# A change to a kernel

A Trainium2 kernel in raw Bass. Each change is traced through the code before it is run; then its result is given, and at the end why.

## The inputs

From the reference program:

~~~python
kernel_name = 'mk_flamingo_gated_d2_seqx_r8_aa52e5'
~~~

The reference program's inputs, by name, type and shape:

~~~text
x: float32 [32, 128, 128]
ctx_1024: float32 [32, 77, 128]
mask_BxSxS2_ik1: int32 [32, 128, 77]
mask_BxS2_bf0: bool [32, 77]
g_xattn: float32 [2]
g_ffn: float32 [2]
L0_xattn_Wq: float32 [128, 128]
L0_xattn_bq: float32 [128]
L0_xattn_Wk: float32 [128, 128]
L0_xattn_bk: float32 [128]
L0_xattn_Wv: float32 [128, 128]
L0_xattn_bv: float32 [128]
L0_xattn_ln_gamma: float32 [128]
L0_xattn_ln_beta: float32 [128]
L0_ffn_up: float32 [8, 256, 128]
L0_ffn_gate: float32 [8, 256, 128]
L0_ffn_down: float32 [8, 128, 256]
L0_ffn_router: float32 [8, 128]
L0_ffn_w_up_s: float32 [256, 128]
L0_ffn_w_gate_s: float32 [256, 128]
L0_ffn_w_down_s: float32 [128, 256]
L1_xattn_Wq: float32 [128, 128]
L1_xattn_bq: float32 [128]
L1_xattn_Wk: float32 [128, 128]
L1_xattn_bk: float32 [128]
L1_xattn_Wv: float32 [128, 128]
L1_xattn_bv: float32 [128]
L1_xattn_Wo: float32 [128, 128]
L1_xattn_bo: float32 [128]
L1_xattn_logit_scale: float32 [16]
L1_xattn_bias_table: float32 [257, 16]
L1_ffn_tile_sigs: float32 [8, 128]
L1_ffn_W: float32 [8, 128, 128]
L1_ffn_b: float32 [8, 128]
~~~

## The kernel

This version passes the check below. Parts that the changes do not touch are left out, as marked.

~~~python
from contextlib import ExitStack
import concourse.bass as bass
import numpy as np
from concourse import mybir
F32 = mybir.dt.float32
BF16 = mybir.dt.bfloat16
I32 = mybir.dt.int32
U32 = mybir.dt.uint32
U8 = mybir.dt.uint8
ALU = mybir.AluOpType
# ... lines 11 to 16 stand in the diff
NH, HD = 16, 8
# ... lines 18 to 28 stand in the diff
NEG = -3.0e38
PADDED = -(2.0 ** 100)
C_IDENT = 0
C_TRI = C_IDENT + 128
C_HEAD = C_TRI + 128
C_RANK = C_HEAD + HG
C_SEG = C_RANK + E
C_TILE = C_SEG + E * B
C_ROW = C_TILE + NTILE
C_SPARE = C_ROW + B
C_END = C_SPARE + 4
def constants():
    c = np.zeros((128, C_END), np.float32)
    p = np.arange(128)
    c[:, C_IDENT:C_TRI] = np.eye(128)
    c[:, C_TRI:C_HEAD] = p[:, None] < p[None, :]
    c[:, C_HEAD:C_RANK] = p[:, None] // HD % HG == np.arange(HG)[None, :]
    c[:, C_RANK:C_SEG] = E - np.arange(E)
    c[:, C_SEG:C_TILE] = np.arange(E * B) % B != 0
    c[:, C_TILE:C_ROW] = 128 * np.arange(NTILE)
    c[:, C_ROW:C_SPARE] = SPARE + 128 * np.arange(B)[None, :] + p[:, None]
    r = 4 * p[:, None] + np.arange(4)[None, :]
    c[:, C_SPARE:C_END] = r % SPARE
    return c
def wait(eng, sem, value):
    if isinstance(value, int) and value <= 0:
        return
    eng.wait_ge(sem, value)
def apart(eng, started):
    eng.wait_ge(started, 1)
def pipeline(eng, n, stages, ways=2, begin=None):
    first = min(lag for _, lag in stages)
    stages = [(stage, lag - first) for stage, lag in stages]
    span = max(lag for _, lag in stages)
    head = -(-(span + ways) // ways)
    tail = -(-(n + span) // ways)
    def turn(i):
        if begin:
            begin(i)
        for u in range(ways):
            for stage, lag in stages:
                item = ways * i + u - lag
                if isinstance(item, int) and not 0 <= item < n:
                    continue
                stage(item, (u - lag) % ways)
    for i in range(head):
        turn(i)
    with eng.Fori(head, n // ways) as i:
        turn(i)
    for i in range(n // ways, tail):
        turn(i)
def landed(eng, sems, item, way):
    eng.wait_ge(sems[way], 16 // len(sems) * (item - way) + 16)
def free(eng, sems, item, way):
    if not (isinstance(item, int) and item < len(sems)):
        eng.wait_ge(sems[way], 16 // len(sems) * (item - way))
def phase(f):
    def run(nc, *rest):
        with ExitStack() as own:
            def sb(name, shape, dt=F32):
                return own.enter_context(nc.sbuf_tensor(name, shape, dt))
            f(nc, sb, *rest)
    return run
def build(nc, a, out):
    with ExitStack() as ctx:
        def sb(name, shape, dt=F32):
            return ctx.enter_context(nc.sbuf_tensor(name, shape, dt))
        def sem(name):
            return ctx.enter_context(nc.semaphore(name))
        def sems(stem, names):
            return {n: sem(f"{stem}_{n}") for n in names.split()}
        banks = ctx.enter_context(nc.psum_tensor("bank", [128, 8, 512], F32))
        bank = [banks[:, i, :] for i in range(8)]
        sorted_x = nc.dram_tensor("sorted_x", (SLOTS, D + 1), F32).ap()
        routed = nc.dram_tensor("routed", (SPARE + B * S, D), F32).ap()
        wide_qk = nc.dram_tensor("wide_qk", (NH, S, SK), F32).ap()
        X = sb("X", [128, B, D])
        LG = sb("LG", [128, B, E])
        XN = sb("XN", [128, B, D + 1])
        XNT = sb("XNT", [128, B, S])
# ... lines 109 to 113 left out
        var0 = sb("var0", [128, B])
        rstd0 = sb("rstd0", [128, B])
        cst = sb("cst", [128, C_END])
        ident = cst[:, C_IDENT:C_TRI]
        tri = cst[:, C_TRI:C_HEAD]
        headmask = cst[:, C_HEAD:C_RANK]
        rankrow = cst[:, C_RANK:C_SEG]
        segments = cst[:, C_SEG:C_TILE]
        tilestart = cst[0:1, C_TILE:C_ROW]
        ones = sb("ones", [128, 128])
        onesb = sb("onesb", [128, 128], BF16)
        zeros = sb("zeros", [128, PAIR])
        blank = sb("blank", [128, 4, D + 1])
        power = sb("power", [128, B])
        eps = sb("eps", [128, 1])
        minus = sb("minus", [128, 1])
        gates = sb("gates", [128, 4])
        tg = sb("tg", [128, 4])
        wqT = sb("wqT", [128, D])
        wkT = sb("wkT", [128, D])
        wqk = sb("wqk", [128, D])
        cols = sb("cols", [128, 8])
        m0 = sb("m0", [128, 1])
        uq = sb("uq", [128, 1])
        c0 = sb("c0", [1, 1])
# ... lines 139 to 146 left out
        router = sb("router", [128, E])
        qscale = sb("qscale", [128, 1])
        qbias = sb("qbias", [128, 1])
        wgs = sb("wgs", [128, H])
        wus = sb("wus", [128, H])
        wds = sb("wds", [128, HC, D])
        wgu = sb("wgu", [128, E, 2 * H])
        wdn = sb("wdn", [128, E, HC * D])
        sgn = sb("sgn", [128, T])
        w2 = sb("w2", [128, T, D])
        b2 = sb("b2", [T, D])
        biasQ = sb("biasQ", [128, NH, SK])
# ... lines 159 to 165 stand in the diff
        s_zero = sem("s_zero")
        s_set = sem("s_set")
        s_pe0 = sem("s_pe0")
        s_act0 = sem("s_act0")
        s_dve0 = sem("s_dve0")
        s_pool0 = sem("s_pool0")
        s_stat = sem("s_stat")
        s_var = sem("s_var")
        s_window = sem("s_window")
        s_bias = sem("s_bias")
        padRi = sb("padRi", [1, B * SK], U8)
        row = lambda v: v.rearrange("(o n) -> o n", o=1)
        column = lambda v: v.rearrange("(n o) -> n o", o=1)
        early = [
# ... lines 180 to 183 left out
            (gates[:, 0:2], row(a["g_xattn"]).to_broadcast([128, 2])),
            (gates[:, 2:4], row(a["g_ffn"]).to_broadcast([128, 2])),
            (wv01[:, 0:D], a["wv0"]), (wv01[:, D:2 * D], a["wv1"]),
            (bv01[:, 0:D], row(a["bv0"]).to_broadcast([SK, D])),
            (bv01[:, D:2 * D], row(a["bv1"]).to_broadcast([SK, D])),
            (gain[:, :], row(a["gamma"]).to_broadcast([128, D])),
            (shift[:, :], row(a["beta"]).to_broadcast([128, D])),
            (wk1[:, :], a["wk1"]), (router[:, :], a["router"]), (cst[:, :], a["cst"]),
        ]
        late = [
            (bo1[:, :], row(a["bo1"]).to_broadcast([128, D])),
# ... lines 195 to 197 left out
            (padRi[:, :], row(a["pad"])),
# ... lines 199 to 202 left out
        with nc.Block() as block:
            @block.sync
            def _(sp):
                for q in range(4):
                    sp.dma_start(X[:, QB * q:QB * q + QB, :],
                                 a["x"][QB * q:QB * q + QB].rearrange("b s d -> s b d")).then_inc(s_x[q], 16)
                sp.wait_ge(s_w, 16 * len(early))
                sp.dma_start(wide_qk, bass.AP(tensor=a["table"].tensor, offset=128,
                                              ap=[[a["table"].shape[1], NH], [-1, 128], [1, SK]])).then_inc(s_window, 16)
                for dst, src in late:
                    sp.dma_start(dst, src).then_inc(s_late, 16)
            @block.gpsimd
            def _(pool):
                nc.gpsimd.memset(padR[:, :, :], 0.0)
                for q in range(4):
                    k = slice(QB * q, QB * q + QB)
# ... lines 219 to 221 left out
                    nc.gpsimd.tensor_tensor(nb0[:, k], nmean0[:, k], rstd0[:, k], ALU.mult).then_inc(s_pool0, 1)
            @block.scalar
            def _(act):
# ... lines 225 to 230 left out
                nc.scalar.activation(wqk[:, :], bank[0][:, 0:D], ACT.Copy).then_inc(s_act0, 1)
                nc.scalar.activation(m0[:, :], bank[0][:, D:D + 1], ACT.Copy, scale=D ** -0.5).then_inc(s_act0, 1)
                nc.scalar.activation(uq[:, :], bank[0][:, D + 1:D + 2], ACT.Copy).then_inc(s_act0, 1)
                nc.scalar.activation(c0[:, :], bank[0][0:1, D + 2:D + 3], ACT.Copy, scale=D ** -0.5).then_inc(s_act0, 1)
            @block.tensor
            def _(pe):
                pe.wait_ge(s_w, 16 * len(early))
                nc.tensor.matmul(bank[0][:, 0:D], wkT[:, :], wqT[:, :], start=True, stop=True)
                nc.tensor.matmul(bank[0][:, D:D + 1], wqT[:, :], cols[:, 1:2], start=True, stop=True)
# ... lines 240 to 243 left out
            def _(dve):
                nc.vector.memset(blank[:, :, :], 0.0).then_inc(s_set, 1)
# ... lines 246 to 252 left out
                def then(ins):
                    step[0] += 1
                    ins.then_inc(s_stat, 1)
                    dve.wait_ge(s_stat, step[0])
                for q in range(4):
# ... lines 258 to 264 left out
                    then(nc.vector.tensor_tensor(var, me, mo, ALU.subtract))
                    then(nc.vector.scalar_tensor_tensor(out=var, in0=var, scalar=D / 4.0, in1=var,
                                                        op0=ALU.mult, op1=ALU.mult))
                    then(nc.vector.tensor_tensor(mean, stats0[:, k, 2], stats0[:, k, 5], ALU.add))
                    then(nc.vector.tensor_tensor(var, var, mean, ALU.add))
                    then(nc.vector.tensor_tensor(mean, me, mo, ALU.add))
                    then(nc.vector.tensor_scalar(mean, mean, -0.5, None, ALU.mult))
                    nc.vector.tensor_scalar(var, var, 1.0 / D, EPS, ALU.mult, ALU.add).then_inc(s_var, 1)
                dve.wait_ge(s_w, 16 * len(early))
                dve.wait_ge(s_set, 1)
                nc.vector.tensor_copy(blank[:, :, D], cst[:, C_SPARE:C_END])
                dve.wait_ge(s_act0, 2)
                for t in (gain, shift):
                    nc.vector.tensor_scalar(t[:, :], t[:, :], tg[:, 0:1], None, ALU.mult)
                nc.vector.tensor_scalar(qscale[:, :], qscale[:, :], 4.0, HD ** -0.5, ALU.min, ALU.mult).then_inc(s_dve0, 1)
                dve.wait_ge(s_dve0, 1)
                nc.vector.tensor_tensor(qbias[:, :], cols[:, 2:3], qscale[:, :], ALU.mult)
                rows = cst[:, C_ROW:C_SPARE].rearrange("p (b o) -> p b o", o=1)
                nc.vector.tensor_copy(XN[:, :, D:D + 1], rows).then_inc(s_dve0, 1)
        attend_0(nc, sem, sems, bank, a, locals())
        feed_forward_0(nc, sem, sems, bank, locals())
        attend_1(nc, sem, sems, bank, out, locals())
@phase
def attend_0(nc, sb, sem, sems, bank, a, m):
    X, XN, XNT, K1T, V1, LG = (m[k] for k in ("X", "XN", "XNT", "K1T", "V1", "LG"))
    nb0, rstd0, power, ident, ones, zeros = (m[k] for k in ("nb0", "rstd0", "power", "ident", "ones", "zeros"))
    wqk, m0, uq, c0, wk1, cols = (m[k] for k in ("wqk", "m0", "uq", "c0", "wk1", "cols"))
    wv01, bv01, gain, shift, router = (m[k] for k in ("wv01", "bv01", "gain", "shift", "router"))
    started, eps, nmax, sorted_x = m["s_set"], m["eps"], m["nmax"], m["sorted_x"]
    tg, wo1, bo1, w2, b2, wds, wdn = (m[k] for k in ("tg", "wo1", "bo1", "w2", "b2", "wds", "wdn"))
    two = range(2)
    PK = PAIR * SK
    ctxT = [sb(f"ctxT{u}", [128, PK]) for u in two]
    mask = [sb(f"mask{u}", [128, PAIR, SK], I32) for u in two]
# ... lines 299 to 303 left out
    xnT = [sb(f"xnT{u}", [128, PAIR, S]) for u in two]
    sm = [sb(f"sm{u}", [128, PAIR, SK]) for u in two]
    P = [sb(f"P{u}", [128, PAIR, SK]) for u in two]
    PT = [sb(f"PT{u}", [SK, PAIR, S]) for u in two]
# ... lines 308 to 319 left out
    xn1T = [sb(f"xn1T{u}", [128, PAIR, S]) for u in two]
    mr = [sb(f"mr{u}", [128, PAIR]) for u in two]
    nb1 = [sb(f"nb1{u}", [128, PAIR]) for u in two]
    bXT, bS, bPT, bU, bV, bMK, bT2, bLG = bank
    U = bU[:, 0:PAIR * (D + 1)].rearrange("p (b d) -> p b d", b=PAIR)
    s = sems("a", "set kv_v kv_m vev mev mb xn xT xnT sc sm mx ex pT pTs u ust umv ves vru t1 xb x1 "
                  "xst xmv vx r1 mr nb xn1 xn1c xT2 xT2s lg lgs uvr")
    l_ctx = [sem(f"a_ctx{u}") for u in two]
    l_mask = [sem(f"a_mask{u}") for u in two]
    with nc.Block() as block:
        @block.sync
        def _(sp):
            def load(g, u):
                wait(sp, s["kv_m"], g - 1)
                sp.dma_start(ctxT[u][:, :], a["ctxT"][:, bass.ds(g, 1), :].rearrange("p g k -> p (g k)")).then_inc(l_ctx[u], 16)
                wait(sp, s["mb"], g - 1)
                sp.dma_start(mask[u][:, :, :], a["mask"][:, bass.ds(PAIR * g, PAIR), :]).then_inc(l_mask[u], 16)
            def weights(g, u):
                for dst, src in ((m["wgu"], a["wgu"]), (m["wdn"], a["wdn"])):
                    parts = lambda v: v.rearrange("p e h -> p (e h)").rearrange("p (g h) -> p g h", g=NG)
                    sp.dma_start(parts(dst[:, :, :])[:, bass.ds(g, 1), :], parts(src)[:, bass.ds(g, 1), :]).then_inc(m["s_late"], 16)
            pipeline(sp, NG, [(load, 0), (weights, 0)])
            for q in range(SLOTS // 512):
                sp.dma_start(sorted_x[512 * q:512 * q + 512].rearrange("(p r) d -> p (r d)", p=128),
                             m["blank"][:, :, :].rearrange("p r d -> p (r d)")).then_inc(m["s_zero"], 16)
            sp.wait_ge(m["s_window"], 16)
            sp.dma_start(m["biasQ"][:, :, :], m["wide_qk"].rearrange("h q k -> q h k")).then_inc(m["s_bias"], 16)
        @block.tensor
        def _(pe):
            def norm_T(g, u):
                pe.wait_ge(s["xn"], g + 1)
                wait(pe, s["xnT"], g)
                for b in range(PAIR):
                    last = nc.tensor.transpose(bXT[:, b * 128:b * 128 + 128], xn[u][:, b, :], ident)
                last.then_inc(s["xT"], 1)
            def project(g, u):
                landed(pe, l_ctx, g, u)
                if isinstance(g, int) and g == 0:
# ... lines 358 to 377 left out
            def probs_T(g, u):
                pe.wait_ge(s["ex"], g + 1)
                wait(pe, s["pTs"], g)
                for b in range(PAIR):
                    last = nc.tensor.transpose(bPT[0:SK, b * 128:b * 128 + 128], P[u][:, b, :], ident)
# ... lines 383 to 390 left out
            def norm1_T(g, u):
                pe.wait_ge(s["xn1"], g + 1)
                wait(pe, s["xT2s"], g)
                for b in range(PAIR):
                    last = nc.tensor.transpose(bT2[:, b * 128:b * 128 + 128], xn1[u][:, b, :], ident)
                last.then_inc(s["xT2"], 1)
            def logits(g, u):
                pe.wait_ge(s["xT2s"], g + 1)
                wait(pe, s["lgs"], g)
                for b in range(PAIR):
                    last = nc.tensor.matmul(bLG[:, b * E:b * E + E], xn1T[u][:, b, :], router[:, :], start=True, stop=True)
                last.then_inc(s["lg"], 1)
            pipeline(pe, NG, [
                (project, 1), (norm_T, 0), (logits, 6), (probs_T, 2), (norm1_T, 5), (scores, 1), (weigh, 2)])
        @block.scalar
        def _(act):
            def exps(g, u):
                act.wait_ge(s["mx"], g + 1)
                wait(act, s["pT"], g - 1)
                for b in range(PAIR):
                    last = nc.scalar.activation(P[u][:, b, :], sm[u][:, b, :], ACT.Exp, bias=nmax[:, bass.ds(PAIR * g + b, 1)])
                last.then_inc(s["ex"], 1)
            def norm_T(g, u):
                act.wait_ge(s["xT"], g + 1)
                wait(act, s["sc"], g - 1)
                nc.scalar.activation(xnT[u][:, :, :].rearrange("p b s -> p (b s)"), bXT[:, 0:PAIR * S],
                                     ACT.Copy).then_inc(s["xnT"], 1)
            def probs_T(g, u):
                act.wait_ge(s["pT"], g + 1)
                wait(act, s["u"], g - 1)
                nc.scalar.activation(PT[u][:, :, :].rearrange("p b s -> p (b s)"), bPT[0:SK, 0:PAIR * S],
                                     ACT.Copy).then_inc(s["pTs"], 1)
# ... lines 423 to 430 left out
            def norm1_T(g, u):
# ... lines 432 to 435 left out
                nc.scalar.activation(XNT[:, bass.ds(PAIR * g, PAIR), :], src, ACT.Copy).then_inc(s["xT2s"], 1)
            def logits(g, u):
                act.wait_ge(s["lg"], g + 1)
                nc.scalar.activation(LG[:, bass.ds(PAIR * g, PAIR), :], bLG[:, 0:PAIR * E].rearrange("p (b e) -> p b e", b=PAIR),
                                     ACT.Copy).then_inc(s["lgs"], 1)
            def norm(g, u):
                wait(act, s["xT"], g - 1)
# ... lines 443 to 459 left out
        def _(dve):
# ... lines 461 to 463 left out
            def mask_bias(g, u):
                landed(dve, l_mask, g, u)
                wait(dve, s["sm"], g - 1)
                nc.vector.tensor_scalar(mbias[u][:, :, :], mask[u][:, :, :], 0.0, NEG, ALU.is_equal,
                                        ALU.mult).then_inc(s["mb"], 1)
            def masked(g, u):
# ... lines 470 to 475 left out
                nc.vector.tensor_reduce(nmax[:, bass.ds(PAIR * g, PAIR)], sm[u][:, :, :], AX.X, ALU.max, negate=True).then_inc(s["mx"], 1)
# ... lines 477 to 485 left out
            def attend_stats(g, u):
# ... lines 487 to 492 left out
                nc.vector.tensor_scalar(es[u][:, :], U[:, :, D], EPS ** 0.5, None, ALU.mult)
# ... lines 494 to 499 left out
                for b in range(PAIR):
                    last = nc.vector.scalar_tensor_tensor(out=t1[u][:, b, :], in0=U[:, b, 0:D], scalar=mv[u][:, b, 0:1],
                                                          in1=gain[:, :], op0=ALU.subtract, op1=ALU.mult)
                last.then_inc(s["t1"], 1)
            def residual(g, u):
# ... lines 505 to 508 left out
                for b in range(PAIR):
                    last = nc.vector.scalar_tensor_tensor(out=X[:, bass.ds(PAIR * g + b, 1), :], in0=t1[u][:, b:b + 1, :],
                                                          scalar=ru[u][:, b:b + 1], in1=xb[u][:, b:b + 1, :],
                                                          op0=ALU.mult, op1=ALU.add)
# ... lines 513 to 515 left out
                for b in range(PAIR):
                    last = nc.vector.bn_stats(st1[u][:, b, :], X[:, bass.ds(PAIR * g + b, 1), :])
# ... lines 518 to 523 left out
            pipeline(dve, NG, [
                (values, 1), (residual, 3), (masked, 1), (attend_stats, 2), (mask_bias, 0)])
            dve.wait_ge(m["s_late"], 16 * m["n_late"])
            for t, g in ((wds, 2), (wdn, 2), (wo1, 1), (bo1, 1), (w2, 3)):
                nc.vector.tensor_scalar(t[:], t[:], tg[:, g:g + 1], None, ALU.mult)
            nc.vector.tensor_scalar(b2[:, :], b2[:, :], tg[0:T, 3:4], None, ALU.mult)
            nc.vector.tensor_scalar(m["padR"][0:1, :, :].rearrange("p b k -> p (b k)"), m["padRi"][:, :], PADDED, None, ALU.mult)
        @block.gpsimd
        def _(pool):
            def shifted(g, u):
                wait(pool, s["x1"], g - 1)
                nc.gpsimd.tensor_tensor(xb[u][:, :, :], X[:, bass.ds(PAIR * g, PAIR), :],
                                        shift[:, :].rearrange("p (o d) -> p o d", o=1).to_broadcast([128, PAIR, D]),
                                        ALU.add).then_inc(s["xb"], 1)
            def inv_std1(g, u):
# ... lines 539 to 544 left out
                nc.gpsimd.tensor_tensor(mr[u][:, :], mv1[u][:, :, 0], r1[u][:, :], ALU.mult).then_inc(s["mr"], 1)
                pool.wait_ge(s["mr"], g + 1)
                nc.gpsimd.tensor_tensor(nb1[u][:, :], zeros[:, 0:PAIR], mr[u][:, :], ALU.subtract).then_inc(s["nb"], 1)
            def keep(g, u):
                pool.wait_ge(s["xn1"], g + 1)
                nc.gpsimd.tensor_copy(XN[:, bass.ds(PAIR * g, PAIR), 0:D], xn1[u][:, :, :]).then_inc(s["xn1c"], 1)
            def inv_std0(g, u):
                pool.wait_ge(s["umv"], g + 1)
                wait(pool, s["x1"], g - 1)
                nc.gpsimd.tensor_tensor(vr[u][:, :], es[u][:, :], es[u][:, :], ALU.mult).then_inc(s["ves"], 1)
                pool.wait_ge(s["ves"], g + 1)
                nc.gpsimd.tensor_tensor(vr[u][:, :], vr[u][:, :], mv[u][:, :, 1], ALU.add).then_inc(s["uvr"], 1)
                pool.wait_ge(s["uvr"], g + 1)
                nc.gpsimd.tensor_tensor(ru[u][:, :], vr[u][:, :], power[:, 0:PAIR], ALU.pow).then_inc(s["vru"], 1)
            pipeline(pool, NG, [
                (keep, 4), (shifted, 0), (inv_std1, 2), (inv_std0, 1)])
@phase
def feed_forward_0(nc, sb, sem, sems, bank, m):
# ... lines 563 to 569 stand in the diff
    OH = sb("OH", [128, B, E])
    counts = sb("counts", [128, E, B])
    upto = sb("upto", [128, E, B])
    padi = sb("padi", [128, E], I32)
    pad = sb("pad", [128, E])
    ends = sb("ends", [128, E])
# ... lines 576 to 588 stand in the diff
    hid = [sb(f"hid{u}", [128, H]) for u in two]
    hidT = [sb(f"hidT{u}", [128, HC, 128]) for u in two]
    ys = [sb(f"ys{w}", [128, D]) for w in range(WAYS)]
    s_r = sem("r_step")
    s_rank = sem("r_rank")
    s_slot = sem("r_slot")
# ... lines 595 to 618 stand in the diff
            pool.wait_ge(m["s_zero"], 16 * (SLOTS // 512))
            pool.wait_ge(s_slot, 1)
# ... lines 621 to 633 stand in the diff
            def hidden(c):
                for k in range(HC):
                    gate, up = bank_of[k]
                    wait(pe, s["hT"], HC * (c - 1) + k + 1)
                    x = XNT[:, 4 * c:4 * c + 4, :]
                    nc.tensor.matmul(gate[:, :], wgs[:, k * 128:k * 128 + 128], x, start=True, stop=True)
                    nc.tensor.matmul(up[:, :], wus[:, k * 128:k * 128 + 128], x, start=True, stop=True).then_inc(s["hid"], 1)
            def down(c):
                u = c % 2
                pe.wait_ge(s["hT"], HC * c + HC)
                wait(pe, s["add"], c - 1)
                for t in range(4):
                    for k in range(HC):
                        last = nc.tensor.matmul(bank[4 + u][:, t * 128:t * 128 + 128], hT[u][k][:, t * 128:t * 128 + 128],
                                                wds[:, k, :], start=(k == 0), stop=(k == HC - 1))
                last.then_inc(s["down"], 1)
            hidden(0)
            pe.wait_ge(s_r, 5)
            nc.tensor.matmul(bRank[:, 0:B * E], tri, flat, start=True, stop=True)
            nc.tensor.matmul(bCount[:, 0:B * E], ones[:, :], flat, start=True, stop=True).then_inc(s_rank, 1)
            for c in range(1, NC):
# ... lines 655 to 697 stand in the diff
            nc.scalar.activation(sgn[:, :], sgn[:, :], ACT.Sign)
            for c in range(NC):
                for k in range(HC):
# ... lines 701 to 722 stand in the diff
            def then(ins):
                step[0] += 1
                ins.then_inc(s_r, 1)
                dve.wait_ge(s_r, step[0])
            def product(c):
                u = c % 2
                for k in range(HC):
                    dve.wait_ge(s["silu"], HC * c + k + 1)
                    wait(dve, s["down"], c - 1)
                    nc.vector.tensor_tensor(hT[u][k][:, :], sg[k][:, :], bank_of[k][1][:, :], ALU.mult).then_inc(s["hT"], 1)
            def add(c):
                dve.wait_ge(s["down"], c + 1)
                x = X[:, 4 * c:4 * c + 4, :]
                nc.vector.tensor_tensor(x, x, bank[4 + c % 2][:, :].rearrange("p (b d) -> p b d", b=4), ALU.add).then_inc(s["add"], 1)
            wide = lambda t: t.rearrange("p (b o) -> p b o", o=1).to_broadcast([128, B, E])
            then(nc.vector.tensor_reduce(best[:, :], LG[:, :, :], AX.X, ALU.max))
            then(nc.vector.tensor_tensor(cand[:, :, :], LG[:, :, :], wide(best[:, :]), ALU.is_equal))
            then(nc.vector.tensor_tensor(cand[:, :, :], cand[:, :, :],
                                         rankrow.rearrange("p (o e) -> p o e", o=1).to_broadcast([128, B, E]), ALU.mult))
            then(nc.vector.tensor_reduce(best[:, :], cand[:, :, :], AX.X, ALU.max))
            then(nc.vector.tensor_tensor(OH[:, :, :], cand[:, :, :], wide(best[:, :]), ALU.is_equal))
            product(0)
            dve.wait_ge(s_rank, 1)
            then(nc.vector.tensor_copy(counts[:, :, :], bCount[:, 0:B * E].rearrange("p (b e) -> p e b", e=E)))
            then(nc.vector.tensor_tensor_scan(upto[:, :, :].rearrange("p e b -> p (e b)"), segments,
                                              counts[:, :, :].rearrange("p e b -> p (e b)"), 0.0, ALU.mult, ALU.add))
            then(nc.vector.tensor_scalar(padi[:, :], upto[:, :, B - 1], 127.0, None, ALU.add))
            then(nc.vector.tensor_scalar(padi[:, :], padi[:, :], 7, 7, ALU.arith_shift_right, ALU.logical_shift_left))
            then(nc.vector.tensor_copy(pad[:, :], padi[:, :]))
            then(nc.vector.tensor_tensor_scan(ends[:, :], ones[:, 0:E], pad[:, :], 0.0, ALU.mult, ALU.add))
            then(nc.vector.tensor_tensor(pad[:, :], ends[:, :], pad[:, :], ALU.subtract))
            then(nc.vector.tensor_tensor(upto[:, :, :], upto[:, :, :], counts[:, :, :], ALU.subtract))
            then(nc.vector.tensor_tensor(upto[:, :, :], upto[:, :, :],
                                         pad[:, :].rearrange("p (e o) -> p e o", o=1).to_broadcast([128, E, B]), ALU.add))
            then(nc.vector.tensor_tensor(where[:, :, :], bRank[:, 0:B * E].rearrange("p (b e) -> p b e", e=E),
                                         upto[:, :, :].rearrange("p e b -> p b e"), ALU.add))
            then(nc.vector.tensor_tensor(where[:, :, :], where[:, :, :], OH[:, :, :], ALU.mult))
            then(nc.vector.tensor_reduce(slotf[:, :], where[:, :, :], AX.X, ALU.add))
            nc.vector.tensor_copy(slot[:, :], slotf[:, :]).then_inc(s_slot, 1)
# ... lines 762 to 797 stand in the diff
    headmask, biasQ, padR, onesb, routed = (m[k] for k in ("headmask", "biasQ", "padR", "onesb", "routed"))
    wq1, qscale, qbias, wo1, bo1 = (m[k] for k in ("wq1", "qscale", "qbias", "wo1", "bo1"))
    sgn, w2, b2, rankrow = (m[k] for k in ("sgn", "w2", "b2", "rankrow"))
    started, eps, minus = m["s_set"], m["eps"], m["minus"]
    two = range(2)
    x2 = [sb(f"x2{u}", [128, D]) for u in two]
    x2b = [sb(f"x2b{u}", [128, D]) for u in two]
    st2 = [sb(f"st2{u}", [128, 6]) for u in two]
# ... lines 806 to 811 left out
    xn2T = [sb(f"xn2T{u}", [128, S]) for u in two]
    QT = [sb(f"QT{u}", [128, S]) for u in two]
# ... lines 814 to 820 left out
    PT = [sb(f"PRT{u}", [SK, HG * S]) for u in two]
    OS = [sb(f"OS{u}", [128, NCH, S]) for u in two]
    rden = [sb(f"rden{u}", [128, NCH, HG]) for u in two]
    AO = [sb(f"AO{u}", [128, D]) for u in two]
    AOT = [sb(f"AOT{u}", [128, S]) for u in two]
# ... lines 826 to 833 left out
    xn3T = [sb(f"xn3T{u}", [128, S]) for u in two]
    am = [sb(f"am{u}", [128, 4, T]) for u in two]
    OH = [sb(f"OH{u}", [128, T]) for u in two]
    OHT = [sb(f"OHT{u}", [T, S]) for u in two]
# ... lines 838 to 841 left out
    bS, bP, bO, bA, bB, bF = bank[0:2], bank[2:4], bank[4], bank[5], bank[6], bank[7]
# ... lines 843 to 846 left out
    s = sems("d", "set clear x2 x2b st2 mv2 v2 r2 nb2 xn2 xT xTs q qs kb vp sc sb mx su lo ex pT pTs pv os oT "
                  "rd ao aT aTs y x3 st3 mv3 v3 r3 nb3 xn3 zT zTs sg am oh hT hTs f pk fb x3b s4 s2 s1 res")
    st_o = [sem(f"d_out{u}") for u in two]
    l_y = [sem(f"d_y{u}") for u in two]
    N = NCH
    with nc.Block() as block:
        @block.tensor
        def _(pe):
            pe.wait_ge(s["set"], 1)
            def norm_T(b, u):
                pe.wait_ge(s["xn2"], b + 1)
                wait(pe, s["qs"], b)
                nc.tensor.transpose(bA[:, 0:128], xn2[u][:, :], ident).then_inc(s["xT"], 1)
            def queries(b, u):
                pe.wait_ge(s["xTs"], b + 1)
                nc.tensor.matmul(bA[:, 0:128], wq1[:, :], xn2T[u][:, :], start=True, stop=True).then_inc(s["q"], 1)
            def scores(half):
                def stage(b, u):
# ... lines 865 to 868 left out
                    for i in two:
                        nc.tensor.matmul(bS[i][:, 0:HG * SK], onesb[:, :],
                                         padR[:, bass.ds(b, 1), :].to_broadcast([128, HG, SK]), start=True, stop=False)
                    for i in two:
                        rows = slice(32 * (2 * half + i), 32 * (2 * half + i) + 32)
# ... lines 874 to 901 left out
            def mixed_T(b, u):
                pe.wait_ge(s["ao"], b + 1)
                nc.tensor.transpose(bB[:, 0:128], AO[u][:, :], ident).then_inc(s["aT"], 1)
# ... lines 905 to 907 left out
            def norm3_T(b, u):
                pe.wait_ge(s["xn3"], b + 1)
                wait(pe, s["x3b"], b)
                nc.tensor.transpose(bF[:, 0:128], xn3[u][:, :], ident).then_inc(s["zT"], 1)
# ... lines 912 to 914 left out
            def maps(k):
                def stage(b, u):
                    if k == 0:
                        pe.wait_ge(s["hTs"], b + 1)
# ... lines 919 to 922 left out
            def choice_T(b, u):
                pe.wait_ge(s["oh"], b + 1)
                nc.tensor.transpose(bF[0:T, 0:128], OH[u][:, :], ident).then_inc(s["hT"], 1)
# ... lines 926 to 934 left out
        def _(act):
            def norm_T(b, u):
                act.wait_ge(s["xT"], b + 1)
                wait(act, s["q"], b - 1)
                nc.scalar.activation(xn2T[u][:, :], bA[:, 0:128], ACT.Copy).then_inc(s["xTs"], 1)
# ... lines 940 to 951 left out
            def probs_T(c):
                def stage(b, u):
                    act.wait_ge(s["pT"], N * b + c + 1)
                    wait(act, s["pv"], N * b + c - 1)
                    nc.scalar.activation(PT[c % 2][:, :], bP[c % 2][0:SK, :], ACT.Copy if c * HG < HH else ACT.Exp).then_inc(s["pTs"], 1)
                return stage
            def norm2(b, u):
                act.wait_ge(s["nb2"], b + 1)
                wait(act, s["xT"], b - 1)
# ... lines 961 to 967 left out
            def heads(b, u):
                act.wait_ge(s["pv"], N * (b + 1))
                wait(act, s["oT"], b - 1)
                nc.scalar.activation(OS[u][:, :, :].rearrange("p c s -> p (c s)"), bO[:, :], ACT.Copy).then_inc(s["os"], 1)
            def mixed_T(b, u):
                act.wait_ge(s["aT"], b + 1)
                wait(act, s["y"], b - 1)
                nc.scalar.activation(AOT[u][:, :], bB[:, 0:128], ACT.Copy).then_inc(s["aTs"], 1)
            def norm3_T(b, u):
                act.wait_ge(s["zT"], b + 1)
                wait(act, s["f"], 2 * (b - 1))
                nc.scalar.activation(xn3T[u][:, :], bF[:, 0:128], ACT.Copy).then_inc(s["zTs"], 1)
            def choice_T(b, u):
                act.wait_ge(s["hT"], b + 1)
                wait(act, s["fb"], b - 1)
                nc.scalar.activation(OHT[u][:, :], bF[0:T, 0:128], ACT.Copy).then_inc(s["hTs"], 1)
# ... lines 984 to 988 left out
        def _(dve):
# ... lines 990 to 995 left out
            nc.vector.tensor_scalar(dead[:, :], nmax[:, :], 4.0, 0.0, ALU.mult, ALU.mult).then_inc(s["clear"], 1)
# ... lines 997 to 1012 left out
                    nc.vector.tensor_tensor(half(SC[u][:, k, :]), bSS, half(biasQ[:, k, :]), ALU.add).then_inc(s["sb"], 1)
# ... lines 1014 to 1020 left out
            def lower(h):
                def stage(b, u):
                    dve.wait_ge(s["mx"], NHF * b + h + 1)
                    k = slice(h * HH, (h + 1) * HH)
                    nc.vector.tensor_scalar(low[u][:, k], top[u][:, k], -1.0, None, ALU.mult).then_inc(s["lo"], 1)
# ... lines 1026 to 1034 left out
            def mix(b, u):
# ... lines 1036 to 1040 left out
                nc.vector.tensor_tensor(AO[u][:, :].rearrange("p (c j r) -> p c j r", c=NCH, j=HG), v[:, :, :, 0:HD],
                                        rden[u][:, :, :].rearrange("p c (j o) -> p c j o", o=1).to_broadcast([128, NCH, HG, HD]),
                                        ALU.mult).then_inc(s["ao"], 1)
# ... lines 1044 to 1055 left out
            def choose(b, u):
                dve.wait_ge(s["sg"], b + 1)
                wait(dve, s["hT"], b - 1)
# ... lines 1059 to 1062 left out
                nc.vector.scalar_tensor_tensor(out=t[:, 1, :], in0=bF[:, 0:T], scalar=t[:, 0, 0:1], in1=rankrow,
                                               op0=ALU.is_equal, op1=ALU.mult).then_inc(s["am"], 1)
# ... lines 1065 to 1068 left out
            def pick(k):
                def stage(b, u):
# ... lines 1071 to 1073 left out
                    nc.vector.tensor_tensor(picked[u][:, k * HT:(k + 1) * HT, :],
                                            bF[:, :].rearrange("p (t d) -> p t d", t=HT),
                                            OH[u][:, k * HT:(k + 1) * HT].rearrange("p (t o) -> p t o", o=1).to_broadcast([128, HT, D]),
                                            ALU.mult).then_inc(s["pk"], 1)
# ... lines 1078 to 1088 left out
        def _(pool):
            pool.wait_ge(s["set"], 1)
            def keys(b, u):
                wait(pool, s["sc"], N * (b - 1))
                nc.gpsimd.tensor_tensor(KB[u][:, :, :], K1T[:, bass.ds(b, 1), :].to_broadcast([128, HG, SK]),
                                        headmask.rearrange("p (h o) -> p h o", o=1).to_broadcast([128, HG, SK]),
                                        ALU.mult).then_inc(s["kb"], 1)
            def values(b, u):
                wait(pool, s["pv"], N * (b - 1))
                nc.gpsimd.tensor_copy(VP[u][:, :, 0:HD],
                                      V1[:, bass.ds(b, 1), :].rearrange("k o (h d) -> k (o h) d", h=NH)).then_inc(s["vp"], 1)
            def stream(b, u):
# ... lines 1101 to 1103 left out
                one = lambda t: t[u][:, :].rearrange("p (o d) -> p o d", o=1)
                nc.gpsimd.tensor_tensor(one(x2), X[:, bass.ds(b, 1), :], one(y), ALU.add).then_inc(s["x2"], 1)
# ... lines 1106 to 1109 left out
            def inv_std(x):
                mv, ve, nm, r, nb, ready, mid, done, shift, used = x
                def stage(b, u):
# ... lines 1113 to 1115 left out
                    nc.gpsimd.tensor_tensor(nm[u][:, :], mv[u][:, 0:1], minus[:, :], ALU.mult).then_inc(s[mid], 1)
# ... lines 1117 to 1119 left out
                    nc.gpsimd.tensor_tensor(nb[u][:, :], nm[u][:, :], r[u][:, :], ALU.mult).then_inc(s[shift], 1)
# ... lines 1121 to 1137 left out
        def _(sp):
            def load(b, u):
                wait(sp, s["x2"], b - 1)
                sp.dma_start(y[u][:, :], routed[SPARE:SPARE + B * S].rearrange("(b p) d -> b p d", b=B)[bass.ds(b, 1)]
                             .rearrange("o p d -> (o p) d")).then_inc(l_y[u], 16)
            def store(b, u):
                sp.wait_ge(s["res"], b + 1)
                sp.dma_start(out[bass.ds(b, 1)].rearrange("o s d -> (o s) d"), res[u][:, :]).then_inc(st_o[u], 16)
            pipeline(sp, B, [(load, 0), (store, 8)])
            for u in two:
                sp.wait_ge(st_o[u], 8 * B)
# ... lines 1149 to 1182 left out
~~~

## The check

Each version is built for the chip and then run in the instruction-level simulator with its race detector on. The run must end, and the outputs must be finite and agree with the reference within bounds. A version can fail by a data race, a semaphore race, a deadlock, NaN or inf, wrong values, a read of memory that it has not written, or a refusal by the build. The simulator fills memory that was never written with NaN and refuses most reads of bytes that still belong to an earlier tile.

## Change 1, to the kernel above

~~~diff
--- before.py
+++ after.py
@@ -11,6 +11,7 @@
 ACT = mybir.ActivationFunctionType
 AX = mybir.AxisListType
 B, S, D = 32, 128, 128
+SPARE = 512
 SK = 77
 E, H = 8, 256
 HC = H // 128
@@ -18,11 +19,10 @@
 HG = 4
 NCH = NH // HG
 T = 8
-NTILE = 40
-SLOTS = NTILE * 128
-SPARE = 512
-TILES, UP, DOWN = 4, 1, 4
-TURNS = (NTILE + DOWN) // TILES
+NTILE = B * S // 128 + E - 1
+SLOTS = -(-NTILE * 128 // SPARE) * SPARE
+PER_WORD = 4
+WORDS = -(-NTILE // PER_WORD)
 PAIR = 2
 NG = B // PAIR
 EPS = 1e-5
@@ -159,7 +159,7 @@
         padR = sb("padR", [128, B, SK], BF16)
         nmax = sb("nmax", [128, B])
         slot = sb("slot", [128, B], U32)
-        turn_experts = sb("turn_experts", [1, TURNS], I32)
+        tile_experts = sb("tile_experts", [1, WORDS], I32)
         s_w = sem("s_w")
         s_late = sem("s_late")
         s_x = [sem(f"s_x{q}") for q in range(4)]
@@ -563,7 +563,7 @@
     X, XN, XNT, LG, ones, tri = (m[k] for k in ("X", "XN", "XNT", "LG", "ones", "tri"))
     ident, sgn, s_late, n_late = (m[k] for k in ("ident", "sgn", "s_late", "n_late"))
     rankrow, segments, tilestart = (m[k] for k in ("rankrow", "segments", "tilestart"))
-    slot, turn_experts, sorted_x, routed = (m[k] for k in ("slot", "turn_experts", "sorted_x", "routed"))
+    slot, tile_experts, sorted_x, routed = (m[k] for k in ("slot", "tile_experts", "sorted_x", "routed"))
     wgs, wus, wds, wgu, wdn = (m[k] for k in ("wgs", "wus", "wds", "wgu", "wdn"))
     best = sb("best", [128, B])
     cand = sb("cand", [128, B, E])
@@ -576,13 +576,12 @@
     where = sb("where", [128, B, E])
     slotf = sb("slotf", [128, B])
     past = sb("past", [1, NTILE, E])
-    tef = sb("tef", [1, DOWN + NTILE + 2 * TILES])
-    packed = sb("packed", [1, TURNS])
+    tef = sb("tef", [1, WORDS, PER_WORD])
+    packed = sb("packed", [1, WORDS])
     two, WAYS = range(2), 4
     sg = [sb(f"sg{c}", [128, 512]) for c in range(HC)]
     hT = [[sb(f"hT{u}{c}", [128, 512]) for c in range(HC)] for u in two]
-    xs = [sb(f"xs{u}", [128, D]) for u in two]
-    targets = sb("targets", [128, NTILE])
+    xs = [sb(f"xs{w}", [128, D + 1]) for w in range(WAYS)]
     to = sb("to", [128, NTILE], U32)
     xsT = [sb(f"xsT{u}", [128, 128]) for u in two]
     act_g = [sb(f"actg{u}", [128, H]) for u in two]
@@ -595,24 +594,21 @@
     s_table = sem("r_table")
     s_scat = sem("r_scat")
     s = sems("f", "hid silu hT down add")
-    l_x = [sem(f"e_x{u}") for u in two]
-    l_targets = sem("e_targets")
-    s_to = sem("e_to")
+    l_x = [sem(f"e_x{w}") for w in range(WAYS)]
     st_y = [sem(f"e_y{w}") for w in range(WAYS)]
-    e = sems("e", "xT xTs h silu hid hT hTs y ys")
+    e = sems("e", "xT xTs h silu hid hT hTs y to ys")
     NC = B * S // 512
     bank_of = [(bank[0], bank[1]), (bank[2], bank[3])]
     bRank, bCount = bank[6], bank[7]
-    bX, bH, bHT, bY = bank[0:2], bank[2:4], bank[4:6], bank[6:8]
-    rows = lambda t, i, k: t.rearrange("(t p) d -> t p d", p=128)[bass.ds(i, 1), :, k].rearrange("o p d -> (o p) d")
+    bX, bH, bHT, bY = bank[6:8], bank[0:2], bank[2:4], bank[4:6]
     with nc.Block() as block:
         @block.sync
         def _(sp):
-            def load(t, u):
-                wait(sp, e["xT"], t - 1)
-                sp.dma_start(xs[u][:, :], rows(sorted_x, t, slice(0, D))).then_inc(l_x[u], 16)
             sp.wait_ge(s_scat, 16 * B)
-            pipeline(sp, NTILE, [(load, 0)])
+            for t in range(NTILE):
+                wait(sp, e["xT"], t - WAYS + 1)
+                wait(sp, e["to"], t - WAYS + 1)
+                sp.dma_start(xs[t % WAYS][:, :], sorted_x[128 * t:128 * t + 128, :]).then_inc(l_x[t % WAYS], 16)
             sp.wait_ge(m["s_bias"], 16)
         @block.gpsimd
         def _(pool):
@@ -621,13 +617,13 @@
             for b in range(B):
                 nc.gpsimd.indirect_dma_start(sorted_x, bass.IndirectOffsetOnAxis(ap=slot[:, b:b + 1], axis=0),
                                              XN[:, b, :], None).then_inc(s_scat, 16)
-            pool.wait_ge(s_to, 1)
             for t in range(NTILE):
+                pool.wait_ge(e["to"], t + 1)
                 pool.wait_ge(e["ys"], t + 1)
                 nc.gpsimd.indirect_dma_start(routed, bass.IndirectOffsetOnAxis(ap=to[:, t:t + 1], axis=0),
                                              ys[t % WAYS][:, :], None).then_inc(st_y[t % WAYS], 16)
             for w in range(WAYS):
-                pool.wait_ge(st_y[w], 16 * NTILE // WAYS)
+                pool.wait_ge(st_y[w], 16 * len(range(w, NTILE, WAYS)))
         @block.tensor
         def _(pe):
             flat = OH[:, :, :].rearrange("p b e -> p (b e)")
@@ -655,43 +651,50 @@
                 hidden(c)
                 down(c - 1)
             down(NC - 1)
-            def rows_T(t, w):
-                u = w % 2
-                landed(pe, l_x, t, u)
+            def rows_T(t):
+                pe.wait_ge(l_x[t % WAYS], 16 * (t // WAYS + 1))
                 wait(pe, e["xTs"], t - 1)
-                nc.tensor.transpose(bX[u][:, 0:128], xs[u][:, :], ident).then_inc(e["xT"], 1)
-            now = [None]
-            def lookup(i):
-                now[0] = nc.tensor.value_load(turn_experts[0:1, bass.ds(i, 1)], min_val=0, max_val=E ** (2 * TILES) - 1)
-            def expert(place):
-                return ((now[0] >> (3 * place)) & (E - 1)).with_bounds(min_val=0, max_val=E - 1)
-            def up(t, w):
-                u = w % 2
+                nc.tensor.transpose(bX[t % 2][:, 0:128], xs[t % WAYS][:, 0:D], ident).then_inc(e["xT"], 1)
+            words, experts = {}, {}
+            def lookup(t):
+                i, place = divmod(t, PER_WORD)
+                if place == 0:
+                    words[i] = nc.tensor.value_load(tile_experts[0:1, i:i + 1], min_val=0, max_val=E ** PER_WORD - 1)
+                w = words[i]
+                of = (w >> (3 * place)) if place else w
+                experts[t] = (of & (E - 1)).with_bounds(min_val=0, max_val=E - 1)
+            def up(t):
                 pe.wait_ge(e["xTs"], t + 1)
                 wait(pe, e["hid"], t - 1)
-                of = expert((w + UP) % TILES)
-                nc.tensor.matmul(bH[u][:, :], xsT[u][:, :], wgu[:, bass.ds(of, 1), :], start=True, stop=True).then_inc(e["h"], 1)
-            def hidden_T(t, w):
-                u = w % 2
+                nc.tensor.matmul(bH[t % 2][:, :], xsT[t % 2][:, :], wgu[:, bass.ds(experts[t], 1), :],
+                                 start=True, stop=True).then_inc(e["h"], 1)
+            def hidden_T(t):
                 pe.wait_ge(e["hid"], t + 1)
                 wait(pe, e["hTs"], t - 1)
-                if isinstance(t, int) and t < 2:
+                for k in range(HC):
+                    last = nc.tensor.transpose(bHT[t % 2][:, k * 128:k * 128 + 128], hid[t % 2][:, k * 128:k * 128 + 128], ident)
+                last.then_inc(e["hT"], 1)
+            def down_e(t):
+                pe.wait_ge(e["hTs"], t + 1)
+                wait(pe, e["ys"], t - 1)
+                if t < 2:
                     pe.wait_ge(s["add"], NC)
                 for k in range(HC):
-                    last = nc.tensor.transpose(bHT[u][:, k * 128:k * 128 + 128], hid[u][:, k * 128:k * 128 + 128], ident)
-                last.then_inc(e["hT"], 1)
-            def down_e(t, w):
-                u = w % 2
-                pe.wait_ge(e["hTs"], t + 1)
-                wait(pe, e["ys"], t - 1)
-                of = expert(TILES + (w + DOWN) % TILES)
-                for k in range(HC):
-                    last = nc.tensor.matmul(bY[u][:, 0:D], hidT[u][:, k, :], wdn[:, bass.ds(of, 1), k * D:(k + 1) * D],
+                    last = nc.tensor.matmul(bY[t % 2][:, 0:D], hidT[t % 2][:, k, :],
+                                            wdn[:, bass.ds(experts[t], 1), k * D:(k + 1) * D],
                                             start=(k == 0), stop=(k == HC - 1))
                 last.then_inc(e["y"], 1)
             pe.wait_ge(s_table, 1)
-            pipeline(pe, NTILE, [
-                (rows_T, 0), (down_e, DOWN), (hidden_T, 3), (up, UP)], TILES, begin=lookup)
+            for t in range(-2, NTILE + 3):
+                if 0 <= t < NTILE:
+                    up(t)
+                if 0 <= t + 2 < NTILE:
+                    lookup(t + 2)
+                    rows_T(t + 2)
+                if 0 <= t - 2 < NTILE:
+                    hidden_T(t - 2)
+                if 0 <= t - 3 < NTILE:
+                    down_e(t - 3)
         @block.scalar
         def _(act):
             act.wait_ge(s_late, 16 * n_late)
@@ -701,22 +704,25 @@
                     act.wait_ge(s["hid"], HC * c + k + 1)
                     wait(act, s["hT"], HC * (c - 1) + k + 1)
                     nc.scalar.activation(sg[k][:, :], bank_of[k][0][:, :], ACT.Silu).then_inc(s["silu"], 1)
-            act.wait_ge(s_scat, 16 * B)
-            with nc.allow_non_contiguous_dma(reason="one number of each row"):
-                act.dma_start(targets[:, :], sorted_x.rearrange("(t p) d -> p t d", p=128)[:, :, D]).then_inc(l_targets, 16)
-            def rows_T(t, u):
+            def rows_T(t):
                 act.wait_ge(e["xT"], t + 1)
                 wait(act, e["h"], t - 1)
-                nc.scalar.activation(xsT[u][:, :], bX[u][:, 0:128], ACT.Copy).then_inc(e["xTs"], 1)
-            def silu(t, u):
+                nc.scalar.activation(xsT[t % 2][:, :], bX[t % 2][:, 0:128], ACT.Copy).then_inc(e["xTs"], 1)
+            def silu(t):
                 act.wait_ge(e["h"], t + 1)
                 wait(act, e["hid"], t - 1)
-                nc.scalar.activation(act_g[u][:, :], bH[u][:, 0:H], ACT.Silu).then_inc(e["silu"], 1)
-            def hidden_T(t, u):
+                nc.scalar.activation(act_g[t % 2][:, :], bH[t % 2][:, 0:H], ACT.Silu).then_inc(e["silu"], 1)
+            def hidden_T(t):
                 act.wait_ge(e["hT"], t + 1)
                 wait(act, e["y"], t - 1)
-                nc.scalar.activation(hidT[u][:, :, :].rearrange("p k t -> p (k t)"), bHT[u][:, 0:H], ACT.Copy).then_inc(e["hTs"], 1)
-            pipeline(act, NTILE, [(rows_T, 0), (hidden_T, 3), (silu, 1)])
+                nc.scalar.activation(hidT[t % 2][:, :, :].rearrange("p k t -> p (k t)"), bHT[t % 2][:, 0:H], ACT.Copy).then_inc(e["hTs"], 1)
+            for t in range(-2, NTILE + 2):
+                if 0 <= t < NTILE:
+                    silu(t)
+                if 0 <= t + 2 < NTILE:
+                    rows_T(t + 2)
+                if 0 <= t - 2 < NTILE:
+                    hidden_T(t - 2)
         @block.vector
         def _(dve):
             step = [0]
@@ -762,36 +768,38 @@
             product(1)
             then(nc.vector.tensor_tensor(past[:, :, :], tilestart.rearrange("p (t o) -> p t o", o=1).to_broadcast([1, NTILE, E]),
                                          ends[0:1, :].rearrange("p (o e) -> p o e", o=1).to_broadcast([1, NTILE, E]), ALU.is_ge))
-            then(nc.vector.memset(tef[:, :], 0.0))
-            own = tef[:, DOWN:DOWN + NTILE]
+            then(nc.vector.memset(tef[:, :, :], 0.0))
+            own = tef[:, :, :].rearrange("p i u -> p (i u)")[:, 0:NTILE]
             then(nc.vector.tensor_reduce(own, past[:, :, :], AX.X, ALU.add))
             then(nc.vector.tensor_scalar(own, own, float(E - 1), None, ALU.min))
-            every = lambda first: tef[:, DOWN + first:DOWN + first + TILES * TURNS].rearrange("p (i u) -> p i u", u=TILES)[:, :, 0]
-            firsts = [k - UP for k in range(TILES)] + [k - DOWN for k in range(TILES)]
-            then(nc.vector.tensor_copy(packed[:, :], every(firsts[-1])))
-            for first in firsts[-2:0:-1]:
-                then(nc.vector.scalar_tensor_tensor(out=packed[:, :], in0=packed[:, :], scalar=float(E), in1=every(first),
+            then(nc.vector.tensor_copy(packed[:, :], tef[:, :, PER_WORD - 1]))
+            for u in range(PER_WORD - 2, 0, -1):
+                then(nc.vector.scalar_tensor_tensor(out=packed[:, :], in0=packed[:, :], scalar=float(E), in1=tef[:, :, u],
                                                     op0=ALU.mult, op1=ALU.add))
-            nc.vector.scalar_tensor_tensor(out=turn_experts[:, :], in0=packed[:, :], scalar=float(E), in1=every(firsts[0]),
+            nc.vector.scalar_tensor_tensor(out=tile_experts[:, :], in0=packed[:, :], scalar=float(E), in1=tef[:, :, 0],
                                            op0=ALU.mult, op1=ALU.add).then_inc(s_table, 1)
             for c in range(2, NC):
                 add(c - 2)
                 product(c)
             add(NC - 2)
             add(NC - 1)
-            dve.wait_ge(l_targets, 16)
-            nc.vector.tensor_copy(to[:, :], targets[:, :]).then_inc(s_to, 1)
-            def product_e(t, w):
-                u = w % 2
+            def place(t):
+                dve.wait_ge(l_x[t % WAYS], 16 * (t // WAYS + 1))
+                nc.vector.tensor_copy(to[:, t:t + 1], xs[t % WAYS][:, D:D + 1]).then_inc(e["to"], 1)
+            def product_e(t):
                 dve.wait_ge(e["silu"], t + 1)
                 wait(dve, e["hT"], t - 1)
-                nc.vector.tensor_tensor(hid[u][:, :], act_g[u][:, :], bH[u][:, H:2 * H], ALU.mult).then_inc(e["hid"], 1)
-            def result(t, w):
-                u = w % 2
+                nc.vector.tensor_tensor(hid[t % 2][:, :], act_g[t % 2][:, :], bH[t % 2][:, H:2 * H], ALU.mult).then_inc(e["hid"], 1)
+            def result(t):
                 dve.wait_ge(e["y"], t + 1)
-                free(dve, st_y, t, w)
-                nc.vector.tensor_copy(ys[w][:, :], bY[u][:, 0:D]).then_inc(e["ys"], 1)
-            pipeline(dve, NTILE, [(result, 2), (product_e, 0)], WAYS)
+                wait(dve, st_y[t % WAYS], 16 * (t // WAYS))
+                nc.vector.tensor_copy(ys[t % WAYS][:, :], bY[t % 2][:, 0:D]).then_inc(e["ys"], 1)
+            for t in range(NTILE + 3):
+                if t < NTILE:
+                    product_e(t)
+                    place(t)
+                if t >= 3:
+                    result(t - 3)
 @phase
 def attend_1(nc, sb, sem, sems, bank, out, m):
     X, K1T, V1, power, ident = (m[k] for k in ("X", "K1T", "V1", "power", "ident"))
~~~

### Trace

1. The hunks in order:
   - `SPARE` moves up. `NTILE` = 32 + 8 - 1 = 39. `SLOTS` = ceil(4992/512)*512 = 5120. `PER_WORD` = 4 and `WORDS` = 10.
   - `turn_experts` becomes `tile_experts` [1,10] I32, with the matching rename in `feed_forward_0`.
   - `tef` is [1,10,4] and `packed` is [1,10]. `xs` has four slots of D+1 columns, and `targets` is gone.
   - `l_x` has four semaphores, `e["to"]` is new, and `l_targets` and `s_to` are gone. `bX` = banks 6-7, `bH` = 0-1, `bHT` = 2-3, `bY` = 4-5.
   - The SP load is unrolled with two waits. Pool waits on `e["to"]` per tile and has new final counts.
   - The PE, ACT and DVE expert loops are unrolled. ACT loses its `s_scat` wait and its DMA. DVE packs words differently and gains `place`.

2. Is 39 tiles enough? Eight padded groups over 4096 rows need at most floor((4096 + 8*127)/128) = 39 tiles. The largest slot is below 4992. `sorted_x` still has 5120 rows, zeroed by 10 DMAs of 512, and Pool waits for `16 * (SLOTS // 512)` = 160. `C_ROW` follows `NTILE` inside the constants, so `tilestart` is [1,39]. The definition order holds, because `B`, `S`, `SPARE` and `E` all stand above `NTILE`.

3. Word table. `memset(tef[:, :, :])` fills 40 cells and `own` covers 39, so cell 39 stays 0. `packed` starts from u = 3, the loop adds u = 2 and 1, and the last instruction adds u = 0 into `tile_experts`. The low three bits are therefore tile 4i, which matches `place = t % 4` and `w >> (3*place)`. Each word is at most 4095, which is exact in fp32. Each intermediate step goes through `then`, so its read-after-write is waited for. `own` is clamped to 7, so trailing tiles read expert 7.

4. PE lookup. `pe.wait_ge(s_table, 1)` precedes every `value_load`. The prologue t = -2 does lookup(0), and t = -1 does lookup(1). `up(0)` comes at t = 0 and finds `experts[0]`. lookup(38) runs at t = 36. `down_e(38)` runs at t = 41, the last value of `range(-2, 42)`. Ten loaded words stay referenced. The Trainium skill does not say how many registers an engine has, so that remains a residual build risk.

5. Do the new banks collide with the dense phase?
   - Banks 6-7 held `bRank` and `bCount`. Their DVE reads sit in `then` chains before `s_table`, which gates rows_T(0).
   - Banks 0-3 were the dense gate and up banks. PE's `down(NC - 1)` waits `s["hT"]` for 16, and each product waited for its silu, so ACT and DVE reads are over before up(0) or hidden_T(0).
   - Banks 4-5 are still read by `add`. `down_e` for t < 2 waits `s["add"]` for 8, which was moved to the stage that needs it.

   The Trainium skill's PSUM page wants engines kept apart by bank and quadrant, and these waits do that.

6. PSUM reuse within the loop, at t = 10.
   - up(10) writes bank 0 after `hid` >= 9, so product_e(8) has read it, and product_e(8) itself waited for silu(8).
   - rows_T(12) writes bank 6 after `xTs` >= 11, so ACT has copied tile 10.
   - hidden_T(8) writes bank 2 after `hTs` >= 7, so tile 6 is copied.
   - down_e(7) writes bank 5 after `ys` >= 6, so result(5) is finished.
   - silu and product share a bank, but product_e(t) waits `silu` >= t+1.

7. SBUF reuse.
   - ACT writes `xsT[t%2]` after `h` >= t-1, which is up(t-2) finished.
   - `act_g` waits `hid` >= t-1, `hid` waits `hT` >= t-1, and `hidT` waits `y` >= t-1. Each covers tile t-2.
   - `ys[t%4]` waits `st_y` >= 16*(t//4). For t = 4 that is 16, the full scatter of tile 0. For t = 38 it is 144, which is nine scatters on way 2.

8. `xs` now has two readers, so is either overwritten early? Load t = 4 waits `xT` >= 1 and `to` >= 1, so the transpose and place(0) are both finished with slot 0. Load 38 waits both for 35, which covers tile 34. Loads 0 to 3 need no wait. A semaphore in `l_x` has one DMA in flight: load t+4 follows both waiters of load t. Partial increments from another DMA therefore cannot meet a wait.

9. `to`. Place(t) writes column t from `xs[..., D:D+1]`, which the [128,129] load filled. Pool waits `to` >= t+1 before using column t as offsets, and later DVE writes touch other columns. The same fp32 to U32 copy stood in the replaced code, on values below 4608. Values come from `XN[:, :, D]`, or from `blank` for slots not scattered to.

10. Do two scatters write the same `routed` rows? Spare targets equal slot mod 512, so tiles t and t+4 coincide. Scatter t+4 needs `ys` >= t+5, and result(t+4) waited for the full `st_y` of tile t. Tiles fewer than four apart use different 128-row groups, and real rows are unique. No unordered double write results.

11. Removed ACT waits. `s_scat` gated only the `targets` DMA. SP still waits `16 * B` before its first load, and all ACT work follows `xT`. The unrolled DVE code needs no gate from `l_targets`.

12. Deadlock by turns.
    - PE turn t needs ACT rows_T(t) (ACT turn t-2), product_e(t-2) (DVE turn t-2), ACT hidden_T(t-3) (ACT turn t-1) and result(t-5) (DVE turn t-2).
    - PE rows_T(t+2) needs load t+2, which needs place(t-2), next after product_e(t-2).
    - ACT turn t needs up(t), rows_T(t+2) and hidden_T(t-2), all in PE turn t, plus down_e(t-4) from turn t-1.
    - DVE turn t needs silu(t), hidden_T(t-2) and down_e(t-3). PE turn t reaches the last two without DVE turn t.
    - result(t-3) needs scatter t-7, already released by `ys` and `to`.

    On the first trips, rows_T(0) and rows_T(1) precede up(0) on PE, and ACT has the same order. At the end, ACT does hidden_T(38) at t = 40 and DVE does result(38) at t = 41. No cycle appears.

13. Final counts. Ways 0 to 2 carry 10 scatters (160) and way 3 carries 9 (144), as `len(range(w, NTILE, WAYS))` gives. `xs` grows by 1040 bytes and `targets` goes. The full space sum cannot be formed, and growth is under 1 KiB. One semaphore is added net. Uses of `TILES` or `TURNS` in left-out lines cannot be seen.

14. The riskiest new access is the reload of `xs[t % WAYS]`, now read by both PE and DVE. `wait(sp, e["to"], t - WAYS + 1)` together with the `xT` wait closes it. The bank permutation is closed by `s_table`, the dense `hT` wait and `s["add"]`. The forecast is that this version passes, with register pressure on PE as the main remaining doubt.

Verdict before the run: it passes the check (chance of passing: 90 in 100).

### Result

The version passed the check. It also gave the right result on a Trainium2 chip.

## Why change 1 passed

A near version failed with a data race:

~~~text
RaceCondition: Single-core race (core 0)
WRITE(routed) without proper synchronization with prior op WRITE(routed) that updates e_y3 to 144, but this WRITE only waited on e_y3 >= 128. Both are SDMA packets (numbered per (queue, engine) ring, over the whole run, in the order their producers registered them): prior is packet #67 on SWDGE queue 0 (qPoolDynamic) engine 0; current is packet #70 on SWDGE queue 0 (qPoolDynamic) engine 0: same ring (engine 0), but no packet from #67 up to (not including) #70 carries DMB or WB, and a bit on the later packet itself orders nothing before it. Remedy: DMB or WB on the earlier packet (or one betwee [cut]
[cut]
~~~

From that version to this one:

~~~diff
--- before.py
+++ after.py
@@ -12,4 +12,5 @@
 AX = mybir.AxisListType
 B, S, D = 32, 128, 128
+SPARE = 512
 SK = 77
 E, H = 8, 256
@@ -20,9 +21,7 @@
 T = 8
 NTILE = B * S // 128 + E - 1
-SLOTS = NTILE * 128
-SPARE = 512
+SLOTS = -(-NTILE * 128 // SPARE) * SPARE
 PER_WORD = 4
 WORDS = -(-NTILE // PER_WORD)
-FILL = 3
 PAIR = 2
 NG = B // PAIR
@@ -38,5 +37,5 @@
 C_ROW = C_TILE + NTILE
 C_SPARE = C_ROW + B
-C_END = C_SPARE + FILL
+C_END = C_SPARE + 4
 def constants():
     c = np.zeros((128, C_END), np.float32)
@@ -49,5 +48,6 @@
     c[:, C_TILE:C_ROW] = 128 * np.arange(NTILE)
     c[:, C_ROW:C_SPARE] = SPARE + 128 * np.arange(B)[None, :] + p[:, None]
-    c[:, C_SPARE:C_END] = FILL * p[:, None] + np.arange(FILL)[None, :]
+    r = 4 * p[:, None] + np.arange(4)[None, :]
+    c[:, C_SPARE:C_END] = r % SPARE
     return c
 def wait(eng, sem, value):
@@ -124,5 +124,5 @@
         onesb = sb("onesb", [128, 128], BF16)
         zeros = sb("zeros", [128, PAIR])
-        blank = sb("blank", [128, FILL, D + 1])
+        blank = sb("blank", [128, 4, D + 1])
         power = sb("power", [128, B])
         eps = sb("eps", [128, 1])
@@ -340,6 +340,6 @@
                     sp.dma_start(parts(dst[:, :, :])[:, bass.ds(g, 1), :], parts(src)[:, bass.ds(g, 1), :]).then_inc(m["s_late"], 16)
             pipeline(sp, NG, [(load, 0), (weights, 0)])
-            for q in range(NTILE // FILL):
-                sp.dma_start(sorted_x[128 * FILL * q:128 * FILL * (q + 1)].rearrange("(p r) d -> p (r d)", p=128),
+            for q in range(SLOTS // 512):
+                sp.dma_start(sorted_x[512 * q:512 * q + 512].rearrange("(p r) d -> p (r d)", p=128),
                              m["blank"][:, :, :].rearrange("p r d -> p (r d)")).then_inc(m["s_zero"], 16)
             sp.wait_ge(m["s_window"], 16)
@@ -613,5 +613,5 @@
         @block.gpsimd
         def _(pool):
-            pool.wait_ge(m["s_zero"], 16 * (NTILE // FILL))
+            pool.wait_ge(m["s_zero"], 16 * (SLOTS // 512))
             pool.wait_ge(s_slot, 1)
             for b in range(B):
~~~

The place most likely to break is the DRAM scatter into `routed`. Padding slots take their target from `blank`, filled with `c[:, C_SPARE:C_END] = r % SPARE`. With `r` running 0 to 511 over each 512-row fill, a padding slot s writes row s mod 512, so only tiles a multiple of four apart share spare rows. Result(t+4) waits `st_y[t % WAYS]` for `16 * (t // WAYS)` with its own t, which is the full count of tile t, and Pool scatters only after that result's `ys`.

The near version had `FILL = 3`: spare rows repeated every 384 slots, so tiles t and t+3 shared rows while `WAYS` stayed 4. Pool issues 32 scatters into `sorted_x` first, so packets #67 and #70 are likely tiles 35 and 38. Tile 35 brings `e_y3` to 144; before tile 38 the latest way-3 wait is result(35)'s 16*8 = 128, which covers tile 31.

The deciding rule is in the message and in the Trainium skill's DMA page: two DMA writes of the same bytes are not ordered by sharing a queue or engine; a wait for the full count orders them. The period of four, set in the `C_SPARE` line, the `blank` shape and the fill loop, matches the wait distance. The near version on a chip: not run.

The trace in hindsight. The forecast was right. Step 10 decided it: tiles t and t+4 coincide modulo 512, and result(t+4) waits the full `st_y` of tile t. That is exactly the distance the near version broke. Step 14 ranked the `xs` reload as riskiest instead, though step 10 had already closed the scatter. The pass settles the doubts about PE registers for ten loaded words (step 4), SBUF space, and `TILES` or `TURNS` in left-out lines (step 13), which had rested on unseen code or unknown limits.

To carry over. When padding rows scatter to a repeating set of spare DRAM rows, compare the repeat period in tiles with the distance that the completion waits cover; here a period of three under waits four apart leaves two writes of the same rows unordered, even on one queue.
